# A change to a kernel

A Trainium2 kernel in raw Bass. Each change is traced through the code before it is run; then its result is given, and at the end why.

## The inputs

The reference program's inputs, by name, type and shape:

~~~text
x: float32 [1250, 1024]
src: int32 [21250]
dst: int32 [21250]
edge_weight: float32 [21250]
L0_gnn_bias: float32 [1024]
L0_ffn_enc_W: float32 [1024, 256]
L0_ffn_enc_b: float32 [256]
L0_ffn_s2c_W: float32 [256, 64]
L0_ffn_s2c_b: float32 [64]
L0_ffn_rW1: float32 [64, 64]
L0_ffn_rb1: float32 [64]
L0_ffn_rW2: float32 [64, 8]
L0_ffn_rb2: float32 [8]
L0_ffn_We1: float32 [8, 64, 128]
L0_ffn_be1: float32 [8, 128]
L0_ffn_We2: float32 [8, 128, 64]
L0_ffn_be2: float32 [8, 64]
L0_ffn_c2s_W: float32 [64, 256]
L0_ffn_c2s_b: float32 [256]
L0_ffn_dec_W: float32 [256, 1024]
L0_ffn_dec_b: float32 [1024]
L0_ffn_ln_g: float32 [1024]
L0_ffn_ln_b: float32 [1024]
L1_gnn_W: float32 [1024, 1024]
L1_gnn_b: float32 [1024]
L1_ffn_w_gate: float32 [384, 1024]
L1_ffn_w_up: float32 [384, 1024]
L1_ffn_w_down: float32 [1024, 384]
~~~

## The kernel

This version passes the check below. Parts that the changes do not touch are left out, as marked.

~~~python
from contextlib import ExitStack
import concourse.bass as bass
import numpy as np
from concourse import mybir
F32 = mybir.dt.float32
F32R = mybir.dt.float32r
BF16 = mybir.dt.bfloat16
F16 = mybir.dt.float16
U16 = mybir.dt.uint16
U32 = mybir.dt.uint32
I32 = mybir.dt.int32
ALU = mybir.AluOpType
ACT = mybir.ActivationFunctionType
AX = mybir.AxisListType
RMAX = bass.bass_isa.ReduceOp.max
N = 1250
D = 1024
E = 21250
P = 125
TILES = N // P
PAIRS = TILES // 2
ET = E // P
EH = ET // 2
WIN = 32
BLOCKS = 40
# ... lines 26 to 32 stand in the diff
QI = 384
QC = QI // 128
PAIR = 2 * P
EPS = 1e-5
X3_STEPS = 5
LAYER0 = ("gnn_bias", "ffn_enc_W", "ffn_enc_b", "ffn_s2c_W", "ffn_s2c_b", "ffn_rW1", "ffn_rb1", "ffn_rW2",
          "ffn_rb2", "ffn_We1", "ffn_be1", "ffn_We2", "ffn_be2", "ffn_c2s_W", "ffn_c2s_b", "ffn_dec_W",
          "ffn_dec_b", "ffn_ln_g", "ffn_ln_b")
STEPS = 15
MAGIC = 12582912.0
class Link:
    def __init__(self, eng, sem, base=0):
        self.eng, self.sem, self.base, self.n = eng, sem, base, 0
    def __call__(self, ins):
        self.step(ins)
        self.wait()
    def step(self, ins):
        ins.then_inc(self.sem, 1)
        self.n += 1
    def wait(self):
        self.eng.wait_ge(self.sem, self.base + self.n)
def sb(nc, ctx, name, shape, dt=F32):
    return ctx.enter_context(nc.sbuf_tensor(name, shape, dt))
def psum(nc, ctx, name, shape, dt=F32):
    return ctx.enter_context(nc.psum_tensor(name, shape, dt))
def sems(nc, ctx, *names):
    return [ctx.enter_context(nc.semaphore(n)) for n in names]
def build_matrices(nc, src, dst, weight, x, X, ident, WT, CT, dinv, deg_dram):
    with ExitStack() as ctx:
# ... lines 62 to 70 stand in the diff
        first = sb(nc, ctx, "first", [EH, BLOCKS + 4])
        ends = sb(nc, ctx, "ends", [EH, 4])
        touch = sb(nc, ctx, "touch", [EH, 2, BLOCKS])
        marks = sb(nc, ctx, "marks", [EH, 4, BLOCKS])
# ... lines 75 to 82 stand in the diff
        counts = sb(nc, ctx, "counts", [128, 2, N])
        deg = sb(nc, ctx, "deg", [P, TILES])
        mhalf = sb(nc, ctx, "mhalf", [P, TILES])
        held = sb(nc, ctx, "held", [1, 4])
# ... lines 87 to 96 stand in the diff
        dve_link, pool_link = sems(nc, ctx, "dve_link", "pool_link")
        weights_in = sems(nc, ctx, "weights_in")[0]
        def chunk_pairs(eng, body):
# ... lines 100 to 105 stand in the diff
            for tile, ap in ((dst_i, dst), (src_i, src)):
                sp.dma_start(tile[:, :, :], ap.rearrange("(h q k) -> q h k", h=2, k=P)).then_inc(edges_in, 16)
            sp.dma_start(rows[:, 2], weight.rearrange("(h q k) -> q h k", h=2, k=P)).then_inc(edges_in, 16)
            copied, summed, read = (sp.alloc_register(n) for n in ("copied", "summed", "read"))
            for register, value in ((copied, 3), (summed, 1), (read, 3)):
                sp.reg_mov(register, value)
            def body(g, with_w, last):
                for par in range(2):
                    for q in range(4):
                        sp.wait_ge(block_copied, copied)
                        if q == 0:
                            sp.wait_ge(w_summed, summed)
                            sp.wait_ge(turned, read)
                        lanes = slice(32 * q, 32 * q + 32)
                        sp.dma_start(counts[lanes, par], block_out[0:32, q]).then_inc(moved[par][q], 16)
                        if with_w:
                            for k in range(3):
                                sp.dma_start(parts[lanes, par, k], block_out[32 * k + 32:32 * k + 64, q, 0:D]
                                             ).then_inc(moved[par][q], 16)
                        sp.reg_add(copied, copied, 1)
                        if q == 3:
                            sp.reg_add(summed, summed, 1)
                            sp.reg_add(read, read, 3)
            chunk_pairs(sp, body)
            sp.dma_start(deg_dram.rearrange("(b p) -> p b", p=WIN), degrees[0:32, :],
                         allow_slow_non_contiguous=True).then_inc(deg_out, 16)
            sp.wait_ge(deg_out, 16)
            sp.dma_start(deg[:, :], deg_dram[0:N].rearrange("(t p) -> p t", p=P),
                         allow_slow_non_contiguous=True).then_inc(deg_in, 16)
            sp.wait_ge(deg_in, 16)
        @block.gpsimd
        def _(pool):
            pool.memset(ident[:, :], 0.0).then_inc(pool_link, 1)
            pool.wait_ge(pool_link, 1)
            pool.affine_select(out=ident[:, :], in_=ident[:, :], compare_op=ALU.not_equal, fill=1.0, base=0,
                               pattern=[[-1, 128]], channel_multiplier=1).then_inc(ident_ready, 1)
            pool.iota(iota_i[:, :], [[1, BLOCKS * WIN]], base=0, channel_multiplier=0).then_inc(iota_ready, 1)
            pool.iota(first_i[:, 0:BLOCKS], [[WIN, BLOCKS]], base=0, channel_multiplier=0).then_inc(iota_ready, 1)
            pool.iota(first_i[:, BLOCKS:BLOCKS + 2], [[EH, 2]], base=1, channel_multiplier=1).then_inc(iota_ready, 1)
            pool.iota(first_i[:, BLOCKS + 2:], [[-EH, 2]], base=ET, channel_multiplier=-1).then_inc(iota_ready, 1)
            pool.memset(mhalf[:, :], -0.5).then_inc(iota_ready, 1)
            pool.wait_ge(marks_ready, 1)
            pool.partition_all_reduce(most[:, :, :], marks[:, :, :], EH, RMAX).then_inc(most_ready, 1)
            def hold(k):
                pool.tensor_tensor(held[:, k:k + 1], mhalf[0:1, 0:1], mhalf[0:1, 0:1], ALU.add)
            with pool.Fori(0, WCH // 2) as g:
                for par in range(2):
                    for q in range(4):
                        pool.wait_ge(moved[par][q], 64 * g + 64)
                    hold(2 * par)
                    c = 2 * g + par
                    out = WT[:, bass.ds(c, 1), :].rearrange("p a d -> p (a d)")
                    pool.tensor_tensor(out, parts[:, par, 0], parts[:, par, 1], ALU.add).then_inc(loop_link, 1)
                    pool.wait_ge(loop_link, c + 1)
                    hold(2 * par + 1)
                    pool.tensor_tensor(out, out, parts[:, par, 2], ALU.add).then_inc(w_summed, 1)
            pool.wait_ge(deg_in, 16)
            pool.tensor_scalar(deg[:, :], deg[:, :], 1.0, None, ALU.add).then_inc(pool_link, 1)
            pool.wait_ge(pool_link, 2)
            pool.wait_ge(iota_ready, 5)
            pool.tensor_tensor(dinv[:, :], deg[:, :], mhalf[:, :], ALU.pow).then_inc(dinv_ready, 1)
        @block.vector
        def _(dve):
            link = Link(dve, dve_link)
            dve.wait_ge(edges_in, 48)
            dve.tensor_copy(rows[:, 0], dst_i[:, :, :]).then_inc(rows_ready, 1)
            dve.tensor_copy(rows[:, 1], src_i[:, :, :]).then_inc(rows_ready, 1)
            dve.wait_ge(iota_ready, 4)
            dve.tensor_copy(iota_h[:, :], iota_i[:, :]).then_inc(dve_link, 1)
            link.n += 1
            dve.wait_ge(rows_ready, 1)
            link(dve.tensor_reduce(ends[:, 0:2], rows[:, 0], AX.X, ALU.min))
            link(dve.tensor_reduce(ends[:, 2:4], rows[:, 0], AX.X, ALU.max))
            link(dve.tensor_copy(first[:, :], first_i[:, :]))
            link(dve.tensor_scalar(ends[:, 0:2], ends[:, 0:2], -float(WIN), None, ALU.add))
            for h in range(2):
                link(dve.tensor_scalar(touch[:, h], first[:, 0:BLOCKS], ends[:, h:h + 1], None, ALU.is_gt))
                link(dve.scalar_tensor_tensor(touch[:, h], first[:, 0:BLOCKS], ends[:, 2 + h:3 + h], touch[:, h],
                                              ALU.is_le, ALU.mult))
                link(dve.tensor_scalar(marks[:, h], touch[:, h], first[:, BLOCKS + h:BLOCKS + h + 1], None,
                                       ALU.mult))
                ins = dve.tensor_scalar(marks[:, 2 + h], touch[:, h], first[:, BLOCKS + 2 + h:BLOCKS + 3 + h],
                                        None, ALU.mult)
                if h == 0:
# ... lines 190 to 200 stand in the diff
            dve.wait_ge(most_ready, 1)
# ... lines 202 to 233 stand in the diff
                ins = dve.tensor_tensor(CT[0:P, j, P * j:P * j + P], CT[0:P, j, P * j:P * j + P], ident[0:P, 0:P], ALU.add)
            ins.then_inc(diag_ready, 1)
# ... lines 236 to 242 stand in the diff
            pe.wait_ge(edges_in, 48)
            pe.wait_ge(rows_ready, 2)
            pe.wait_ge(ident_ready, 1)
            for k in range(3):
                for h in range(2):
# ... lines 248 to 281 stand in the diff
                for k in range(3):
                    pe.wait_ge(evacuated, 6 * g + 3 * par + k + 1)
                    for j in range(4 * k, min(4 * k + 4, TILES)):
                        ins = pe.transpose(TP[(k + par) % 2][0:P, 128 * (j % 4):128 * (j % 4) + 128],
                                           counts[:, par, P * j:P * j + P], ident[:, :])
                    ins.then_inc(turned, 1)
            def body(g, with_w, last):
                got = 64 * g + 64 if with_w else 64 * g + 16
                for k in (2, 3, 4, 5):
                    build(g, k)
                turn(g, 0, got)
                for k in (6, 7) + (() if last else (8, 9)):
                    build(g, k)
                turn(g, 1, got)
            build(0, 0)
            build(0, 1)
            chunk_pairs(pe, body)
        @block.scalar
        def _(act):
            for t in range(TILES):
                act.dma_start(X[:, t], x[P * t:P * t + P, :]).then_inc(x_in, 16)
            def copy(g, k, last_pair=False):
                b, q = 8 * g + k, k % 4
                act.wait_ge(block_built, b + 1)
                if k >= 8:
                    act.wait_ge(moved[1][q], 64 * g + 64)
                elif k >= 4:
                    act.wait_ge(moved[0][q], 64 * g + (64 if not last_pair else 16))
                act.activation(block_out[:, q], B[k % 2][:, 0:N], ACT.Copy,
                               accum_out=degrees[:, bass.ds(b, 1)]).then_inc(block_copied, 1)
            def evacuate(g, par):
                for k in range(3):
                    j, m = 4 * k, min(4, TILES - 4 * k)
                    act.wait_ge(turned, 6 * g + 3 * par + k + 7)
                    act.activation(CT[0:P, j:j + m, bass.ds(128 * (2 * g + par), 128)],
                                   TP[(k + par) % 2][0:P, 0:128 * m].rearrange("p (j d) -> p j d", j=m),
                                   ACT.Copy).then_inc(evacuated, 1)
            def body(g, with_w, last):
                for k in (2, 3, 4, 5):
                    copy(g, k, last)
                evacuate(g, 0)
                for k in (6, 7) + (() if last else (8, 9)):
                    copy(g, k, last)
                evacuate(g, 1)
            copy(0, 0)
            copy(0, 1)
            chunk_pairs(act, body)
            act.wait_ge(x_in, 16 * TILES)
def wait_at(eng, sem, value, carrier):
    eng.wait_ge(sem, value)
    if not isinstance(value, int):
        eng.nop(nofuse=True)
class Steps:
    def __init__(self, eng, sem, base, carrier):
        self.eng, self.sem, self.base, self.carrier, self.n = eng, sem, base, carrier, 0
    def __call__(self, ins):
        ins.then_inc(self.sem, 1)
        self.n += 1
        wait_at(self.eng, self.sem, self.base + self.n, self.carrier)
def tile_of(X, i):
    return X[:, bass.ds(i, 1), :].rearrange("p a d -> p (a d)")
def layer0(nc, weights, X, ident, WT, scale4, shift4, dinv):
    (bias0, enc_W, enc_b, s2c_W, s2c_b, rW1, rb1, rW2, rb2, We1, be1, We2, be2, c2s_W, c2s_b,
     dec_W, dec_b, ln_g, ln_b) = weights
    with ExitStack() as ctx:
        encW = sb(nc, ctx, "encW", [128, KD, H1])
        decW = sb(nc, ctx, "decW", [128, 2, D])
        s2cW = sb(nc, ctx, "s2cW", [128, 2, M1])
        rW1s = sb(nc, ctx, "rW1s", [M1, M1])
        rW2s = sb(nc, ctx, "rW2s", [M1, EX])
        We1s = sb(nc, ctx, "We1s", [M1, EX, 128])
        We2s = sb(nc, ctx, "We2s", [128, EX, M1])
        c2sW = sb(nc, ctx, "c2sW", [M1, H1])
        encb = sb(nc, ctx, "encb", [128, 2])
        s2cb = sb(nc, ctx, "s2cb", [M1, 1])
        rb1s = sb(nc, ctx, "rb1s", [M1, 1])
        be1s = sb(nc, ctx, "be1s", [128, EX])
        c2sb = sb(nc, ctx, "c2sb", [128, 2])
        rb2r = sb(nc, ctx, "rb2r", [P, EX])
        be2r = sb(nc, ctx, "be2r", [P, EX * M1])
# ... lines 362 to 410 left out
        def pairs(eng, prologue, body):
            prologue()
            with eng.Fori(0, LAST) as p:
# ... lines 414 to 419 left out
        def _(sp):
# ... lines 421 to 424 left out
            def row(v, n):
                return v.rearrange("(a n) -> a n", a=1).broadcast_to([P, n])
# ... lines 427 to 448 left out
        def _(pe):
            hold = pe.alloc_register("pe_hold0")
            pe.reg_mov(hold, 0)
            for free, n in ((tr_free, 2), (y_free, 2), (dec_free, 2), (f_done[0], 1), (f_done[1], 1), (f_ready, 12)):
                pe.sem_inc(free, n)
            def turn(p, k):
                xn = (xn1, xn2)[k - 1]
                wait_at(pe, xn_ready[k - 1], p + 1, hold)
                for j in range(4):
                    wait_at(pe, tr_free, fill(p, k) + j + 1, hold)
                    for c in range(2):
                        for s in range(2):
                            at, f = PAIR * c + P * s, 128 * (2 * j + c)
                            ins = pe.transpose(TR[j % 2][:, at:at + P], xn[:, s, f:f + 128], ident[0:P, 0:P])
# ... lines 463 to 550 left out
        def _(act):
            hold = act.alloc_register("act_hold0")
            act.reg_mov(hold, 0)
# ... lines 554 to 567 left out
            def body(p, n):
# ... lines 569 to 594 left out
                for part in range(4):
                    wait_at(act, dec_free, 4 * p + part + 3, hold)
                    at = dec[:, part // 2, 512 * (part % 2):512 * (part % 2) + 512]
                    act.activation(at, at, ACT.Sigmoid).then_inc(dec_done, 1)
            pairs(act, prologue, body)
        @block.gpsimd
        def _(pool):
            hold = pool.alloc_register("pool_hold0")
            pool.reg_mov(hold, 0)
# ... lines 604 to 610 left out
            def first_norms(p):
                for k, vector, added in ((1, bias0r, x_biased), (2, lnbr, x_shifted)):
                    inverse_root(p, k).then_inc(rstd_ready[k - 1], 1)
                    wait_at(pool, xn_ready[k - 1], p + 1, hold)
                    for s in range(2):
                        t = tile_of(X, 2 * p + s)
                        ins = pool.tensor_tensor(t, t, vector[:, :], ALU.add)
                    ins.then_inc(added, 1)
            def body(p, n):
# ... lines 620 to 623 left out
                for s in range(2):
                    ins = pool.tensor_tensor(dec[:, s, :], dec[:, s, :], lngr[:, :], ALU.mult)
                ins.then_inc(gained, 1)
                inverse_root(p, 4).then_inc(pool_steps, 1)
                pool.tensor_scalar(nmean[:, :], mv[:, 3, :, 0], -1.0, None, ALU.mult).then_inc(pool_steps, 1)
                wait_at(pool, pool_steps, 3 * p + 2, hold)
                pool.tensor_tensor(scale4[:, bass.ds(2 * p, 2)], rstd[:, 3], dinv[:, bass.ds(2 * p, 2)], ALU.mult
                                   ).then_inc(pool_steps, 1)
                wait_at(pool, pool_steps, 3 * p + 3, hold)
                pool.tensor_tensor(shift4[:, bass.ds(2 * p, 2)], nmean[:, :], scale4[:, bass.ds(2 * p, 2)], ALU.mult
# ... lines 634 to 636 left out
        def _(dve):
            hold = dve.alloc_register("dve_hold0")
            dve.reg_mov(hold, 0)
# ... lines 640 to 644 left out
            def norm(step, p, k, rows):
# ... lines 646 to 653 left out
                dve.tensor_scalar(veps[:, k], mv[:, k, :, 1], EPS, None, ALU.add).then_inc(var_ready[k], 1)
            def apply(p, k, s, out, rows):
                return dve.tensor_scalar(out, rows, mv[:, k - 1, s, 0:1], rstd[:, k - 1, s:s + 1],
                                         ALU.subtract, ALU.mult)
# ... lines 658 to 666 left out
            def add_gnn(p, part):
# ... lines 668 to 672 left out
                return dve.tensor_tensor(t, Y[half][0:P, :], t, ALU.add).then_inc(y_free, 1)
# ... lines 674 to 685 left out
            def body(p, n):
# ... lines 687 to 692 left out
                dve.tensor_tensor(logits[:, :, :], f[0:P, 0:2 * EX].rearrange("p (s e) -> p s e", s=2),
                                  rb2r[:, :].unsqueeze(1).broadcast_to([P, 2, EX]), ALU.add).then_inc(f_done[1], 1)
# ... lines 695 to 701 left out
                dve.tensor_tensor(lead[:, :, 0], top8[:, :, 0], top8[:, :, 1], ALU.subtract)
                dve.tensor_tensor(lead[:, :, 1], top8[:, :, 1], top8[:, :, 0], ALU.subtract).then_inc(lead_ready, 1)
                step(dve.tensor_copy(top_f[:, :, :], top_i[:, :, :]))
                wait_at(dve, share_ready, p + 1, hold)
                for s in range(2):
                    for out, k in ((first, 0), (gates, 1)):
                        ins = dve.tensor_scalar(out[:, s], iota8[:, :], top_f[:, s, k:k + 1], share[:, s, k:k + 1],
                                                ALU.is_equal, ALU.mult)
                step(ins)
                step(dve.tensor_tensor(gates[:, :, :], gates[:, :, :], first[:, :, :], ALU.add))
                for s in range(2):
                    f = computed(p, 8 + s)
                    ins = dve.tensor_tensor(mixed[:, s], f[0:P, :], be2r[:, :], ALU.add).then_inc(f_done[s], 1)
                wait_at(dve, f_done[0], 6 * p + 4 + 2, hold)
                wait_at(dve, f_done[1], 6 * p + 4 + 2, hold)
                for s in range(2):
                    m = mixed[:, s].rearrange("p (e m) -> p e m", e=EX)
                    ins = dve.tensor_tensor(m, m, gates[:, s].unsqueeze(2).broadcast_to([P, EX, M1]), ALU.mult)
                step(ins)
                for s in range(2):
                    dve.tensor_reduce(moe[:, s], mixed[:, s].rearrange("p (e m) -> p m e", e=EX), AX.X, ALU.add
# ... lines 723 to 731 left out
                for part in range(4):
                    s, half = part // 2, part % 2
                    wait_at(dve, dec_ready, 4 * p + part + 1, hold)
                    dve.tensor_tensor(dec[:, s, 512 * half:512 * half + 512], DP[half][0:P, :],
                                      decbr[:, 512 * half:512 * half + 512], ALU.add).then_inc(dec_free, 1)
# ... lines 737 to 744 left out
                for s in range(2):
                    t = tile_of(X, 2 * p + s)
                    ins = dve.tensor_tensor(t, t, dec[:, s, :], ALU.add)
# ... lines 748 to 753 left out
def dequantise(dve, step, w, blocks, largest, scale, inverse):
    of_block = [128, blocks, 32]
    step(dve.tensor_reduce(largest, w, AX.X, ALU.max, apply_absolute_value=True))
    step(dve.tensor_scalar(scale, largest, 1.0 / 7.0, 1e-12, ALU.mult, ALU.max))
    step(dve.reciprocal(inverse, scale))
    step(dve.tensor_tensor(w, w, inverse.unsqueeze(2).broadcast_to(of_block), ALU.mult))
    step(dve.tensor_scalar(w, w, MAGIC, None, ALU.add))
    step(dve.tensor_scalar(w, w, -MAGIC, 7.0, ALU.add, ALU.min))
    step(dve.tensor_tensor(w, w, scale.unsqueeze(2).broadcast_to(of_block), ALU.mult))
def aggregate(nc, X, CT, W1, AG, scale4, shift4, w_layer1, w_gate, w_up):
    with ExitStack() as ctx:
        CTf = sb(nc, ctx, "CTf", [P, TILES, N])
# ... lines 766 to 783 left out
        def _(pool):
            for i in range(0, 2):
                ins = pool.tensor_copy(CTf[:, i, :], CT[0:P, i, 0:N])
            ins.then_inc(counts_ready, 1)
        @block.scalar
        def _(act):
            hold = None
            for i in range(2, 6):
                ins = act.activation(CTf[:, i, :], CT[0:P, i, 0:N], ACT.Copy)
            ins.then_inc(counts_ready, 1)
            with act.Fori(0, KD // 2) as g:
                for par in range(2):
                    f = 2 * g + par
                    wait_at(act, agg_ready, f + 3, hold)
                    act.activation(AG[:, bass.ds(f, 1), :].rearrange("p a n -> p (a n)"), A[par][:, 0:N], ACT.Copy
                                   ).then_inc(agg_done, 1)
        @block.vector
        def _(dve):
            hold = None
            def stage(f, par):
                x = X[:, :, bass.ds(128 * f, 128)]
                wait_at(dve, agg_ready, f + 1, hold)
                dve.tensor_tensor(staged[:, par], x, scale4[:, :].unsqueeze(2).broadcast_to([P, TILES, 128]),
                                  ALU.mult).then_inc(shifts, 1)
                wait_at(dve, shifts, f + 1, hold)
                dve.tensor_tensor(staged[:, par], staged[:, par],
                                  shift4[:, :].unsqueeze(2).broadcast_to([P, TILES, 128]), ALU.add
                                  ).then_inc(staged_ready, 1)
            for i in range(6, TILES):
                ins = dve.tensor_copy(CTf[:, i, :], CT[0:P, i, 0:N])
            ins.then_inc(counts_ready, 1)
            with dve.Fori(0, KD // 2) as g:
# ... lines 816 to 823 left out
        def _(pe):
            hold = None
            pe.sem_inc(agg_ready, 2)
            pe.sem_inc(agg_done, 2)
            pe.wait_ge(counts_ready, 3)
            with pe.Fori(0, KD // 2) as g:
                for par in range(2):
# ... lines 831 to 833 left out
                    for i in range(TILES):
                        for at in range(0, N, 512):
                            size = min(512, N - at)
                            ins = pe.matmul(A[par][:, at:at + size], staged[:, par, i, :], CTf[:, i, at:at + size],
                                            start=(i == 0), stop=(i == TILES - 1))
                    ins.then_inc(agg_ready, 1)
def layer1_gnn(nc, X, CT, W1, AG, ident, guT, wdT, dinv, scale5, shift5, largest, bias1, w_down):
    with ExitStack() as ctx:
# ... lines 842 to 863 left out
        def _(sp):
            sp.dma_start(wd[:, :, :], w_down.rearrange("(c p) k -> p c k", p=128)).then_inc(wd_in, 16)
            sp.dma_start(biasr[:, :], bias1.rearrange("(a n) -> a n", a=1).broadcast_to([P, D])).then_inc(bias_in, 16)
# ... lines 867 to 869 left out
        def _(pool):
# ... lines 871 to 873 left out
            def copy(i, s):
                pool.tensor_copy(agT[:, s], AG[:, :, bass.ds(P * i, P)]).then_inc(copied, 1)
            copy(0, 0)
            copy(1, 1)
            with pool.Fori(0, PAIRS) as g:
                wait_at(pool, var_ready, g + 1, None)
                pool.tensor_tensor(rstd[:, :], veps[:, :], mhalf[:, :], ALU.pow).then_inc(rstd_ready, 1)
                pool.tensor_scalar(nmean[:, :], mv[:, :, 0], -1.0, None, ALU.mult).then_inc(pool_steps, 1)
                wait_at(pool, pool_steps, 2 * g + 1, None)
                pool.tensor_copy(scale5[:, bass.ds(2 * g, 2)], rstd[:, :])
                pool.tensor_tensor(shift5[:, bass.ds(2 * g, 2)], nmean[:, :], rstd[:, :], ALU.mult
# ... lines 885 to 890 left out
        def _(pe):
            pe.sem_inc(tw_done, 2)
            pe.sem_inc(z_free, 4)
# ... lines 894 to 911 left out
            with pe.Fori(0, PAIRS) as g:
# ... lines 913 to 939 left out
        def _(dve):
            dve.wait_ge(wd_in, 16)
            step = Steps(dve, quant_steps, 0, None)
            for c in range(KD):
                dequantise(dve, step, wd[:, c].rearrange("p (b k) -> p b k", k=32), 12, wbig[:, 0], wbig[:, 1],
                           wbig[:, 2])
                dve.sem_inc(wd_ready, 1)
            dve.wait_ge(bias_in, 16)
            dve.wait_ge(zeroed, 2)
            with dve.Fori(0, PAIRS) as g:
                step = Steps(dve, x3_steps, X3_STEPS * g, None)
                for s in range(2):
                    for half in range(2):
                        part = 2 * s + half
                        wait_at(dve, z_ready, 4 * g + part + 1, None)
                        at = slice(512 * half, 512 * half + 512)
                        dve.scalar_tensor_tensor(z[:, s, at], Z[part][0:P, :], dinv[:, bass.ds(2 * g + s, 1)],
                                                 biasr[:, at], ALU.mult, ALU.add).then_inc(z_free, 1)
                wait_at(dve, z_free, 4 * g + 8, None)
                for s in range(2):
                    t = tile_of(X, 2 * g + s)
                    ins = dve.scalar_tensor_tensor(t, z[:, s], 0.0, t, ALU.max, ALU.add)
# ... lines 962 to 969 left out
                dve.tensor_scalar(veps[:, :], mv[:, :, 1], EPS, None, ALU.add).then_inc(var_ready, 1)
                wait_at(dve, rstd_ready, g + 1, None)
                for s in range(2):
                    ins = dve.tensor_scalar(z[:, s], tile_of(X, 2 * g + s), mv[:, s, 0:1], rstd[:, s:s + 1],
                                            ALU.subtract, ALU.mult)
                step(ins)
                ins = dve.tensor_reduce(largest[0:P, bass.ds(2 * g, 2)], z[:, :, :], AX.X, ALU.max,
# ... lines 977 to 980 left out
def quantised_ffn(nc, X, AG, guT, wdT, ident, scale5, shift5, largest, out):
    with ExitStack() as ctx:
# ... lines 983 to 988 left out
        coef = sb(nc, ctx, "coef5", [P, 2, TILES])
# ... lines 990 to 994 left out
        (steps, reduced, q_ready, tq_ready, tq_done, h_ready, h_done, sig_in, sig_out, down_ready, oq_ready,
         o_ready, o_done, stored, loop_steps, coef_ready, found) = sems(
            nc, ctx, "steps6", "reduced", "q_ready", "tq_ready", "tq_done", "h_ready6", "h_done", "sig_in",
            "sig_out", "down_ready", "oq_ready", "o_ready", "o_done", "stored", "loop_steps", "coef_ready", "found")
        G, U = AG[:, 0:QC], AG[:, QC:2 * QC]
        S = AG[:, 2 * QC:2 * QC + 2]
        block = ctx.enter_context(nc.Block())
        def scales(dve, step, a, n, factor=None):
            step(dve.tensor_scalar(sc[:, a:a + n], red[:, a:a + n], 1.0 / 32767.0, 1e-12, ALU.mult, ALU.max))
# ... lines 1004 to 1010 left out
        def _(dve):
# ... lines 1012 to 1015 left out
            for k, c in ((0, scale5), (1, shift5)):
                ins = dve.tensor_scalar(coef[:, k], c[:, :], sc[0:P, 8:9], None, ALU.mult)
            ins.then_inc(coef_ready, 1)
            dve.wait_ge(coef_ready, 1)
            with dve.Fori(0, PAIRS) as g:
                wait_at(dve, tq_ready, 4 * g + 4, None)
                lstep = Steps(dve, loop_steps, 2 * g, None)
                for s in range(2):
                    ins = dve.tensor_scalar(q[:, s], tile_of(X, 2 * g + s), coef[:, 0, bass.ds(2 * g + s, 1)],
                                            coef[:, 1, bass.ds(2 * g + s, 1)], ALU.mult, ALU.add)
                lstep(ins)
                for s in range(2):
                    ins = dve.tensor_scalar(q[:, s], q[:, s], MAGIC, None, ALU.add)
                lstep(ins)
                dve.tensor_scalar(q[:, :, :].rearrange("p s d -> p (s d)"), q[:, :, :].rearrange("p s d -> p (s d)"),
                                  -MAGIC, 32767.0, ALU.add, ALU.min).then_inc(q_ready, 1)
                wait_at(dve, h_done, 3 * g + 3 + 3, None)
                dve.tensor_reduce(big2[:, :, bass.ds(g, 1)],
                                  AG[:, 0:2 * QC, bass.ds(PAIR * g, PAIR)].rearrange("p (a m) n -> p a m n", a=2),
# ... lines 1035 to 1039 left out
            for c in range(QC):
                step(dve.tensor_scalar(G[:, c], G[:, c], sc[:, 9:10], MAGIC, ALU.mult, ALU.add))
                step(dve.tensor_scalar(G[:, c], G[:, c], -MAGIC, 32767.0, ALU.add, ALU.min))
                dve.tensor_scalar(G[:, c], G[:, c], sc[:, 1:2], None, ALU.mult).then_inc(sig_in, 1)
            for c in range(QC):
                step(dve.tensor_scalar(U[:, c], U[:, c], sc[:, 10:11], MAGIC, ALU.mult, ALU.add))
                step(dve.tensor_scalar(U[:, c], U[:, c], -MAGIC, 32767.0, ALU.add, ALU.min))
            for c in range(QC):
                dve.wait_ge(sig_out, c + 1)
                s = S[:, c % 2]
                step(dve.tensor_scalar(s, s, 65536.0, MAGIC, ALU.mult, ALU.add))
                step(dve.tensor_scalar(s, s, -MAGIC, 65535.0, ALU.add, ALU.min))
                dve.wait_ge(sig_in, QC)
                dve.scalar_tensor_tensor(G[:, c], s, 1.0 / 65536.0, G[:, c], ALU.mult, ALU.mult).then_inc(oq_ready, 1)
# ... lines 1054 to 1058 left out
            step(dve.tensor_tensor(sc[:, 5:6], sc[:, 3:4], sc[:, 2:3], ALU.mult))
            for c in range(QC):
                step(dve.tensor_scalar(G[:, c], G[:, c], sc[:, 11:12], MAGIC, ALU.mult, ALU.add))
                step(dve.tensor_scalar(G[:, c], G[:, c], -MAGIC, 32767.0, ALU.add, ALU.min))
                step(dve.tensor_tensor(G[:, c], G[:, c], U[:, c], ALU.mult))
                step(dve.tensor_reduce(big3[:, 1, c:c + 1], G[:, c], AX.X, ALU.max, apply_absolute_value=True))
            step(dve.tensor_reduce(big[:, 5:6], big3[:, 1], AX.X, ALU.max))
            dve.tensor_tensor(big[:, 4:5], big[:, 5:6], sc[:, 5:6], ALU.mult).then_inc(found, 1)
            dve.wait_ge(reduced, 4)
            scales(dve, step, 4, 1)
            step(dve.tensor_tensor(sc[:, 6:7], sc[:, 5:6], sc[:, 12:13], ALU.mult))
            with dve.Fori(0, PAIRS) as g:
                lstep = Steps(dve, loop_steps, 2 * PAIRS + g, None)
                lstep(dve.tensor_scalar(oq[:, 0], G[:, :, bass.ds(PAIR * g, PAIR)], sc[:, 6:7], MAGIC,
                                        ALU.mult, ALU.add))
                wait_at(dve, o_ready, 4 * g + 4, None)
                dve.tensor_scalar(oq[:, 1], oq[:, 0], -MAGIC, 32767.0, ALU.add, ALU.min).then_inc(oq_ready, 1)
                for part in range(4):
# ... lines 1077 to 1079 left out
                    dve.scalar_tensor_tensor(t, O[half][0:P, :], sc[0:P, 4:5], t, ALU.mult, ALU.add).then_inc(o_done, 1)
        @block.scalar
        def _(act):
            act.wait_ge(coef_ready, 1)
            with act.Fori(0, PAIRS) as g:
# ... lines 1085 to 1090 left out
                for j in range(QC):
                    wait_at(act, h_ready, 3 * g + j + 1 + 3, None)
                    act.activation(AG[:, 2 * j:2 * j + 2, bass.ds(PAIR * g, PAIR)],
# ... lines 1094 to 1101 left out
        def _(pe):
            for free, n in ((tq_done, 2), (tq_ready, 4), (h_done, 3), (h_ready, 3), (o_done, 2), (o_ready, 4)):
                pe.sem_inc(free, n)
            with pe.Fori(0, PAIRS) as g:
                wait_at(pe, q_ready, g + 1, None)
                for j in range(4):
                    wait_at(pe, tq_done, 4 * g + j + 1, None)
                    for c in range(2):
                        for s in range(2):
                            at, f = PAIR * c + P * s, 128 * (2 * j + c)
                            ins = pe.transpose(TQ[j % 2][:, at:at + P], q[:, s, f:f + 128], ident[0:P, 0:P])
# ... lines 1113 to 1122 left out
            with pe.Fori(0, PAIRS) as g:
# ... lines 1124 to 1132 left out
        def _(sp):
            with sp.Fori(0, PAIRS) as g:
                for s in range(2):
                    sp.wait_ge(o_done, 4 * g + 2 * s + 2 + 2)
                    sp.nop(nofuse=True)
                    sp.dma_start(out.rearrange("(t p) d -> p t d", p=P)[:, bass.ds(2 * g + s, 1), :],
                                 X[:, bass.ds(2 * g + s, 1), :]).then_inc(stored, 16)
            sp.wait_ge(stored, 16 * TILES)
def program(nc, a, out):
    with ExitStack() as top:
        ident = sb(nc, top, "ident", [128, 128])
        X = sb(nc, top, "X", [P, TILES, D])
        CT = sb(nc, top, "CT", [128, TILES, BLOCKS * WIN], U16)
# ... lines 1146 to 1149 left out
        deg_dram = nc.dram_tensor("deg_dram", (BLOCKS * WIN,), F32).ap()
        build_matrices(nc, a["src"], a["dst"], a["edge_weight"], a["x"], X, ident, WT, CT, dinv, deg_dram)
        layer0(nc, [a["L0_" + n] for n in LAYER0], X, ident, WT, scale4, shift4, dinv)
        AG = sb(nc, top, "AG", [128, KD, N])
# ... lines 1154 to 1159 left out
def kernel(**inputs):
# ... lines 1161 to 1166 left out
    out = nc.dram_tensor("out", (N, D), F32, kind="ExternalOutput").ap()
# ... lines 1168 to 1170 left out
~~~

## The check

Each version is built for the chip and then run in the instruction-level simulator with its race detector on. The run must end, and the outputs must be finite and agree with the reference within bounds. A version can fail by a data race, a semaphore race, a deadlock, NaN or inf, wrong values, a read of memory that it has not written, or a refusal by the build. The simulator fills memory that was never written with NaN and refuses most reads of bytes that still belong to an earlier tile.

## Change 1, to the kernel above

~~~diff
--- before.py
+++ after.py
@@ -26,7 +26,8 @@
 CHUNKS = 10
 WCH = D // 128
 KD = D // 128
-RING = 4
+ENDS = 4
+MIDDLE = 2
 H1 = 256
 M1 = 64
 EX = 8
@@ -62,9 +63,11 @@
         dst_i = sb(nc, ctx, "dst_i", [EH, 2, P], I32)
         src_i = sb(nc, ctx, "src_i", [EH, 2, P], I32)
         rows = sb(nc, ctx, "rows", [EH, 3, 2, P])
-        cols = sb(nc, ctx, "cols", [P, 3, ET])
-        coef = sb(nc, ctx, "coef", [P, ET, 4], BF16)
+        record = sb(nc, ctx, "record", [P, ET, 4])
+        coef = record[:, :, :].bitcast(BF16)[:, :, 4:8]
+        weights = sb(nc, ctx, "weights", [P, ET])
         rest = sb(nc, ctx, "rest", [P, 2, ET])
+        zeros = sb(nc, ctx, "zeros", [P, 128], BF16)
         iota_i = sb(nc, ctx, "iota_i", [P, BLOCKS * WIN], I32)
         iota_h = sb(nc, ctx, "iota_h", [P, BLOCKS * WIN], F16)
         first_i = sb(nc, ctx, "first_i", [EH, BLOCKS + 4], I32)
@@ -75,8 +78,8 @@
         most = sb(nc, ctx, "most", [EH, 4, BLOCKS])
         span = sb(nc, ctx, "span", [1, 2, BLOCKS])
         table = sb(nc, ctx, "table", [1, 2, BLOCKS], I32)
-        left = sb(nc, ctx, "left", [P, RING, 128], BF16)
-        right = sb(nc, ctx, "right", [P, RING, N], BF16)
+        left = sb(nc, ctx, "left", [P, ENDS + MIDDLE, 128], BF16)
+        right = sb(nc, ctx, "right", [P, ENDS + MIDDLE, N], BF16)
         block_out = sb(nc, ctx, "block_out", [128, 4, N])
         degrees = sb(nc, ctx, "degrees", [128, BLOCKS])
         parts = sb(nc, ctx, "parts", [128, 2, 3, D])
@@ -87,10 +90,11 @@
         B = [psum(nc, ctx, f"B{i}", [128, 3 * 512]) for i in range(2)]
         TP = [psum(nc, ctx, f"TP{i}", [128, 512]) for i in range(2)]
         (edges_in, rows_ready, iota_ready, ident_ready, cols_turned, cols_ready, coef_ready, marks_ready,
-         most_ready, table_ready, slot_free, pair_ready, block_built, block_copied, w_summed,
+         most_ready, table_ready, front_free, middle_free, back_free, front_ready, middle_ready, back_ready, block_built, block_copied, w_summed,
          turned, evacuated, loop_link, deg_out, deg_in, dinv_ready, x_in, diag_ready) = sems(
             nc, ctx, "edges_in", "rows_ready", "iota_ready", "ident_ready", "cols_turned", "cols_ready",
-            "coef_ready", "marks_ready", "most_ready", "table_ready", "slot_free", "pair_ready",
+            "coef_ready", "marks_ready", "most_ready", "table_ready", "front_free", "middle_free", "back_free",
+            "front_ready", "middle_ready", "back_ready",
             "block_built", "block_copied", "w_summed", "turned", "evacuated", "loop_link",
             "deg_out", "deg_in", "dinv_ready", "x_in", "diag_ready")
         moved = [sems(nc, ctx, *(f"moved{par}{q}" for q in range(4))) for par in range(2)]
@@ -100,6 +104,9 @@
             with eng.Fori(0, WCH // 2) as g:
                 body(g, True, False)
             body(WCH // 2, False, True)
+        def block_range(eng, b):
+            return (eng.value_load(table[0:1, 0, bass.ds(b, 1)], min_val=0, max_val=ET - ENDS),
+                    eng.value_load(table[0:1, 1, bass.ds(b, 1)], min_val=ENDS, max_val=ET))
         block = ctx.enter_context(nc.Block())
         @block.sync
         def _(sp):
@@ -190,11 +197,14 @@
                     link(ins)
             ins.then_inc(marks_ready, 1)
             dve.wait_ge(cols_turned, 1)
-            dve.tensor_copy(cols[:, :, :].rearrange("p a t -> p (a t)"), TP[0][0:P, 0:3 * ET]).then_inc(cols_ready, 1)
-            dve.memset(coef[:, :, 0], 1.0)
+            dve.tensor_copy(weights[:, :], TP[0][0:P, 2 * ET:3 * ET]).then_inc(cols_ready, 1)
+            for k in range(2):
+                dve.tensor_copy(record[:, :, k], TP[0][0:P, k * ET:k * ET + ET]).then_inc(cols_ready, 1)
+            dve.memset(coef[:, :, 0], 1.0).then_inc(coef_ready, 1)
+            dve.memset(zeros[:, :], 0.0).then_inc(coef_ready, 1)
             dve.wait_ge(cols_ready, 1)
-            link(dve.tensor_copy(coef[:, :, 1], cols[:, 2]))
-            link(dve.tensor_tensor(rest[:, 0], cols[:, 2], coef[:, :, 1], ALU.subtract))
+            link(dve.tensor_copy(coef[:, :, 1], weights[:, :]))
+            link(dve.tensor_tensor(rest[:, 0], weights[:, :], coef[:, :, 1], ALU.subtract))
             link(dve.tensor_copy(coef[:, :, 2], rest[:, 0]))
             link(dve.tensor_tensor(rest[:, 1], rest[:, 0], coef[:, :, 2], ALU.subtract))
             dve.tensor_copy(coef[:, :, 3], rest[:, 1]).then_inc(coef_ready, 1)
@@ -202,32 +212,39 @@
             link(dve.tensor_tensor(span[:, 1], most[0:1, 0], most[0:1, 1], ALU.max))
             link(dve.tensor_tensor(span[:, 0], most[0:1, 2], most[0:1, 3], ALU.max))
             link(dve.tensor_scalar(span[:, 0], span[:, 0], -1.0, float(ET), ALU.mult, ALU.add))
-            link(dve.tensor_scalar(span[:, 0], span[:, 0], float(ET - 3), None, ALU.min))
-            link(dve.scalar_tensor_tensor(span[:, 1], span[:, 0], 3.0, span[:, 1], ALU.add, ALU.max))
+            link(dve.tensor_scalar(span[:, 0], span[:, 0], float(ET - ENDS), None, ALU.min))
+            link(dve.scalar_tensor_tensor(span[:, 1], span[:, 0], float(ENDS), span[:, 1], ALU.add, ALU.max))
             dve.tensor_copy(table[:, :, :], span[:, :, :]).then_inc(table_ready, 1)
             dve.wait_ge(table_ready, 1)
-            dve.wait_ge(coef_ready, 1)
-            done = dve.alloc_register("onehots_made")
-            dve.reg_mov(done, 0)
+            dve.wait_ge(coef_ready, 3)
+            dve.wait_ge(cols_ready, 3)
+            made = dve.alloc_register("middles_made")
+            dve.reg_mov(made, 0)
+            def one_hots(b, slot, t):
+                dve.scalar_tensor_tensor(
+                    left[:, slot, :].rearrange("p a (k d) -> p (a k) d", k=4),
+                    iota_h[:, bass.ds(WIN * b, WIN)].unsqueeze(1).broadcast_to([P, 4, WIN]),
+                    record[:, bass.ds(t, 1), 0:1].rearrange("p a k -> p (a k)"),
+                    coef[:, bass.ds(t, 1), :].rearrange("p a k -> p (a k)").unsqueeze(2).broadcast_to([P, 4, WIN]),
+                    ALU.is_equal, ALU.mult)
+                return dve.tensor_scalar(right[:, slot, :].rearrange("p a d -> p (a d)"), iota_h[:, 0:N],
+                                         record[:, bass.ds(t, 1), 1:2].rearrange("p a k -> p (a k)"), None,
+                                         ALU.is_equal)
             def body(g, with_w, last):
                 for k in range(8):
                     b = 8 * g + k
-                    lo = dve.value_load(table[0:1, 0, bass.ds(b, 1)], min_val=0, max_val=ET - 3)
-                    hi = dve.value_load(table[0:1, 1, bass.ds(b, 1)], min_val=3, max_val=ET)
-                    with dve.Fori(lo, hi) as t:
-                        n = dve.snap(done, min_val=0, max_val=BLOCKS * ET)
-                        slot = n % RING
-                        dve.wait_ge(slot_free, n + 1)
-                        dve.scalar_tensor_tensor(
-                            left[:, bass.ds(slot, 1), :].rearrange("p a (k d) -> p (a k) d", k=4),
-                            iota_h[:, bass.ds(WIN * b, WIN)].unsqueeze(1).broadcast_to([P, 4, WIN]),
-                            cols[:, 0, bass.ds(t, 1)],
-                            coef[:, bass.ds(t, 1), :].rearrange("p a k -> p (a k)").unsqueeze(2).broadcast_to([P, 4, WIN]),
-                            ALU.is_equal, ALU.mult)
-                        dve.tensor_scalar(right[:, bass.ds(slot, 1), :].rearrange("p a d -> p (a d)"),
-                                          iota_h[:, 0:N], cols[:, 1, bass.ds(t, 1)], None,
-                                          ALU.is_equal).then_inc(pair_ready, 1)
-                        dve.reg_add(done, done, 1)
+                    lo, hi = block_range(dve, b)
+                    dve.wait_ge(front_free, b + 1)
+                    one_hots(b, slice(0, 1), lo)
+                    one_hots(b, slice(1, 2), lo + 1).then_inc(front_ready, 1)
+                    with dve.Fori(lo + 2, hi - 2) as t:
+                        n = dve.snap(made, min_val=0, max_val=BLOCKS * ET)
+                        dve.wait_ge(middle_free, n + 1)
+                        one_hots(b, bass.ds(n % MIDDLE + ENDS, 1), t).then_inc(middle_ready, 1)
+                        dve.reg_add(made, made, 1)
+                    dve.wait_ge(back_free, b + 1)
+                    one_hots(b, slice(2, 3), hi - 2)
+                    one_hots(b, slice(3, 4), hi - 1).then_inc(back_ready, 1)
             chunk_pairs(dve, body)
             for j in range(TILES):
                 dve.wait_ge(evacuated, 3 * CHUNKS + 2)
@@ -236,7 +253,9 @@
             dve.wait_ge(diag_ready, 1)
         @block.tensor
         def _(pe):
-            pe.sem_inc(slot_free, RING)
+            pe.sem_inc(front_free, 1)
+            pe.sem_inc(middle_free, MIDDLE)
+            pe.sem_inc(back_free, 1)
             for free in (block_copied, evacuated, w_summed):
                 pe.sem_inc(free, 2)
             pe.sem_inc(turned, 6)
@@ -248,34 +267,35 @@
                     at = (2 * k + h) * EH
                     ins = pe.transpose(TP[0][0:P, at:at + EH], rows[:, k, h], ident[0:EH, 0:EH])
             ins.then_inc(cols_turned, 1)
-            pe.wait_ge(cols_ready, 1)
+            pe.wait_ge(cols_ready, 3)
+            pe.wait_ge(coef_ready, 2)
             pe.wait_ge(table_ready, 1)
-            used = pe.alloc_register("onehots_used")
+            used = pe.alloc_register("middles_used")
             pe.reg_mov(used, 0)
-            def one_hot_products(out, start, stop):
-                n = pe.snap(used, min_val=0, max_val=BLOCKS * ET)
-                slot = n % RING
-                pe.wait_ge(pair_ready, n + 1)
-                lhs = left[:, bass.ds(slot, 1), :].rearrange("p a d -> p (a d)")
+            def products(out, slot, start=False, stop=False):
+                lhs = left[:, slot, :].rearrange("p a d -> p (a d)")
                 for at in range(0, N, 512):
                     size = min(512, N - at)
                     ins = pe.matmul(out[:, at:at + size], lhs,
-                                    right[:, bass.ds(slot, 1), at:at + size].rearrange("p a d -> p (a d)"),
-                                    start=start, stop=stop)
-                ins.then_inc(slot_free, 1)
-                if stop:
-                    pe.matmul(out[:, 1535:1536], coef[:, 0:32, :].rearrange("p t k -> p (t k)"),
-                              coef[:, 0, 0:1], start=True, stop=True).then_inc(block_built, 1)
-                pe.reg_add(used, used, 1)
+                                    right[:, slot, at:at + size].rearrange("p a d -> p (a d)"), start=start, stop=stop)
+                return ins
             def build(g, k):
-                b = 8 * g + k
+                b, out = 8 * g + k, B[k % 2]
+                lo, hi = block_range(pe, b)
                 pe.wait_ge(block_copied, b + 1)
-                lo = pe.value_load(table[0:1, 0, bass.ds(b, 1)], min_val=0, max_val=ET - 3)
-                hi = pe.value_load(table[0:1, 1, bass.ds(b, 1)], min_val=3, max_val=ET)
-                one_hot_products(B[k % 2], True, False)
-                with pe.Fori(lo + 1, hi - 1) as t:
-                    one_hot_products(B[k % 2], False, False)
-                one_hot_products(B[k % 2], False, True)
+                pe.wait_ge(front_ready, b + 1)
+                products(out, slice(0, 1), start=True)
+                products(out, slice(1, 2)).then_inc(front_free, 1)
+                with pe.Fori(lo + 2, hi - 2):
+                    n = pe.snap(used, min_val=0, max_val=BLOCKS * ET)
+                    pe.wait_ge(middle_ready, n + 1)
+                    products(out, bass.ds(n % MIDDLE + ENDS, 1)).then_inc(middle_free, 1)
+                    pe.reg_add(used, used, 1)
+                pe.wait_ge(back_ready, b + 1)
+                products(out, slice(2, 3))
+                products(out, slice(3, 4), stop=True).then_inc(back_free, 1)
+                pe.matmul(out[:, 1535:1536], zeros[:, :], zeros[:, 0:1], start=True, stop=True
+                          ).then_inc(block_built, 1)
             def turn(g, par, per):
                 for q in range(4):
                     pe.wait_ge(moved[par][q], per)
~~~

### Trace

1. The diff in order.
 - Constants: `RING` goes; `ENDS = 4` and `MIDDLE = 2` arrive.
 - Buffers: `cols` and the old `coef` are replaced by `record` [125,170,4] fp32, with `coef` a bf16 view of it, plus `weights` and `zeros`.
 - `left` and `right` grow from 4 to 6 slots.
 - Semaphores: `slot_free` and `pair_ready` become free/ready pairs for front, middle and back.
 - `block_range` loads lo and hi from `table` with new bounds.
 - Vector preparation: three copies out of `TP[0]`, two memsets, and new counts on `cols_ready` and `coef_ready`.
 - `span` clamps change from 3 to `ENDS`.
 - Vector body: front in slots 0,1, middle loop in 4,5, back in 2,3.
 - Tensor engine: new credits, new waits, `products`, `build`, and a dummy matmul from `zeros`.

2. Does the bf16 view overlap the two fp32 columns? One record is 16 bytes. `record[:, :, k]`, k=0,1, writes bytes 0-7. The bitcast gives 8 bf16 per record, and `[:, :, 4:8]` is bytes 8-15. Record 169 ends at 170*16 = 2720, the row's end. fp32 starts are multiples of 4 and bf16 starts are multiples of 2. No byte is shared.

3. Who fills each name before its first read? `TP[0]` holds 3*170 = 510 columns: rows k=0 (dst) at 0, k=1 (src) at 170, k=2 (weight) at 340. `weights` takes `2 * ET:3 * ET`, which is right. `record` column 0 is dst and column 1 is src, matching their uses as the left and right comparands. The three copies raise `cols_ready` to 3. `dve.wait_ge(cols_ready, 1)` guards only `weights`, and the first increment belongs to that copy. The queue is strict FIFO, so a later increment cannot replace it. `record` is read after `dve.wait_ge(cols_ready, 3)`.

4. `coef_ready`: memset of column 0 gives 1, memset of `zeros` gives 2, and the last coefficient copy gives 3. The Vector engine waits for 3; columns 1 and 2 are closed by `link`. The tensor engine waits for 2, which needs the `zeros` memset. Could 2 be met by the third copy without that memset? All three increments come from one FIFO engine in that order, so no. The tensor engine never reads `coef` directly now, so 2 is enough for it.

5. Is reuse of `TP[0]` by `turn` safe? The tensor engine passes `pe.wait_ge(cols_ready, 3)` before any build or turn, so all three reads are finished. Had the old value 1 stayed, the copies for k=0,1 would be exposed; it did not stay.

6. The span. The largest mark of the second kind is 170 minus the first touched tile, so lo is that tile, or 170 when nothing touches, then clamped to at most 166. hi is the larger of lo+4 and last touched+1, at most 170. The bounds [0,166] and [4,170] agree. Tiles lo, lo+1, [lo+2, hi-2), hi-2, hi-1 are each taken once where the middle range is not empty. Example lo=10, hi=16: 10,11 | 12,13 | 14,15. Example lo=166, hi=170: 166,167 | an empty range | 168,169. Extra tiles contain no dst in the block, so `is_equal` gives zeros.

7. The second example has an empty middle, which the old loops never had: the old tensor loop `Fori(lo + 1, hi - 1)` ran at least once. Is it reached? Assuming dst is sorted, as the contiguous range favours, block 39 covers nodes 1248 and 1249, with about 34 edges in one or two tiles of 125. Its range is therefore clamped to 166..170, an empty middle range on both engines. If `Fori` tested only at its bottom, tile 168 would be counted twice there. The Trainium skill does not say how a register-bounded `Fori` tests its bound. Nothing printed shows such a bottom test; this stays the chief uncertainty.

8. Front slots by hand. `pe.sem_inc(front_free, 1)`. b=0: the wait for 1 passes, slots 0,1 are written, and `front_ready` becomes 1 on the last `tensor_scalar`. The tensor engine waits for 1, runs six matmuls, and the sixth sets `front_free` to 2. b=1 waits for 2. b=39 waits for 40 = 1+39. The earlier writes and reads carry no increment. FIFO covers the Vector side, and the Trainium skill's TensorE page says matmuls start and complete in program order. Closed.

9. Middle slots: credits 2. n=0 waits for 1 (slot 4), n=1 for 2 (slot 5), n=2 for 3, meaning the tensor engine finished n=0, back in slot 4. `n % MIDDLE + ENDS` lies in 4..5 of 6. `made` and `used` advance over the same table bounds, so they agree across blocks, including through the `Fori` over g, because they are registers.

10. Back slots: the same arithmetic in slots 2,3. Can front b+1 overwrite something the tensor engine still reads as back b? The slots are disjoint.

11. A cycle? The Vector order is front, middle, back; the tensor order is front, middle, back, then turns. Front b+1 needs only front b consumed. The tensor engine stops on `block_copied`, which has credits 2; b=2 waits for 3, copy 0. ACT needs `block_built`, and sync needs copies and turns as before. The Vector engine merely stalls while the tensor engine turns. No new edge points from the tensor engine to later Vector work.

12. PSUM. `start=True` falls on slot 0's matmuls, one per bank (0-511, 512-1023, 1024-1249); the next tiles add. The dummy writes column 1535 in the third bank with `start=True`. By the Trainium skill's PSUM page this clears bits and not data, and the group there has already ended. ACT reads `0:N` only, after `block_built` from the dummy, so neither sums nor bank access are disturbed.

13. Operands. `zeros[:, :]` is 125x128 bf16 and the moving operand 125x1, legal. `record[:, bass.ds(t, 1), 0:1]` flattens to [125,1] fp32 as pointer scalar; `coef` stays the bf16 second tensor. All SBUF inputs start at partition 0, so no quadrant mismatch arises. The indices hi-1 <= 169 and lo+1 <= 167 stay inside 170.

14. Space. Growth is 3656-3400+512+5000 = 5768 bytes per partition. The named buffers of this stage sum to about 91.7 kB, with `ident`, `X` and `CT` 67 kB. `WT`'s declaration is left out; as fp32 of 8x1024 it would be 32.8 kB. That is about 191.5 kB against about 208 KiB, leaving ample room.

15. Weighing. Every handshake closes with exact counts, and the tile partition covers each tile once where the middle range is not empty. The riskiest access is the rewriting of slots 0 and 1 for the next block, closed by `dve.wait_ge(front_free, b + 1)` against the increment on the last front matmul. The residual doubt is the empty middle loop of step 7, which would give wrong values if it ran once on a tile that holds edges of the block. The forecast is a pass.

Verdict before the run: it passes the check (chance of passing: 77 in 100).

### Result

The version passed the check.

## Why change 1 passed

A near version failed with a data race:

~~~text
RaceCondition: Single-core race (core 0)
WRITE(left) without proper synchronization with prior op READ(left) which is PE instruction #22, but this WRITE is only synchronized with PE instructions through #12.
Prior Instruction I-3265 :  PE Matmult out=[dt.float32@B0_set+1535:[[1536, 128], [1, 1]]] in=[dt.bfloat16@right_set:[[7500, 125], [1, 1]], dt.bfloat16@left_set:[[768, 125], [1, 128]]] start_tensor_calc=True stop_tensor_calc=True tile_size=(128, 128) tile_position=(0, 0)  update:S[block_built]++1
[cut]
~~~

From that version to this one:

~~~diff
--- before.py
+++ after.py
@@ -68,4 +68,5 @@
         weights = sb(nc, ctx, "weights", [P, ET])
         rest = sb(nc, ctx, "rest", [P, 2, ET])
+        zeros = sb(nc, ctx, "zeros", [P, 128], BF16)
         iota_i = sb(nc, ctx, "iota_i", [P, BLOCKS * WIN], I32)
         iota_h = sb(nc, ctx, "iota_h", [P, BLOCKS * WIN], F16)
@@ -201,4 +202,5 @@
                 dve.tensor_copy(record[:, :, k], TP[0][0:P, k * ET:k * ET + ET]).then_inc(cols_ready, 1)
             dve.memset(coef[:, :, 0], 1.0).then_inc(coef_ready, 1)
+            dve.memset(zeros[:, :], 0.0).then_inc(coef_ready, 1)
             dve.wait_ge(cols_ready, 1)
             link(dve.tensor_copy(coef[:, :, 1], weights[:, :]))
@@ -215,5 +217,5 @@
             dve.tensor_copy(table[:, :, :], span[:, :, :]).then_inc(table_ready, 1)
             dve.wait_ge(table_ready, 1)
-            dve.wait_ge(coef_ready, 2)
+            dve.wait_ge(coef_ready, 3)
             dve.wait_ge(cols_ready, 3)
             made = dve.alloc_register("middles_made")
@@ -267,4 +269,5 @@
             ins.then_inc(cols_turned, 1)
             pe.wait_ge(cols_ready, 3)
+            pe.wait_ge(coef_ready, 2)
             pe.wait_ge(table_ready, 1)
             used = pe.alloc_register("middles_used")
@@ -292,5 +295,5 @@
                 products(out, slice(2, 3))
                 products(out, slice(3, 4), stop=True).then_inc(back_free, 1)
-                pe.matmul(out[:, 1535:1536], left[:, 0, :], right[:, 0, 0:1], start=True, stop=True
+                pe.matmul(out[:, 1535:1536], zeros[:, :], zeros[:, 0:1], start=True, stop=True
                           ).then_inc(block_built, 1)
             def turn(g, par, per):
~~~

The weakest point is the reuse of slot 0 of `left` and `right`. `front_free` rises on the last front matmul. The Vector engine may then pass `dve.wait_ge(front_free, b + 1)` for the next block while the tensor engine is still in the middle loop, the back slots or the closing dummy matmul.

In the near version that dummy read `left[:, 0, :]` and `right[:, 0, 0:1]`, after the credit had been given. The message names this read: I-3265 has output `B0_set+1535`, inputs `left_set` and `right_set`, and `update:S[block_built]++1`. The write to `left` is ordered only through PE instruction #12, while the read is #22. The writer is cut from the message; likely it is the front `scalar_tensor_tensor` of a later block.

Here the line is `pe.matmul(out[:, 1535:1536], zeros[:, :], zeros[:, 0:1], ...)`. `zeros` is written once, by the memset, and `pe.wait_ge(coef_ready, 2)` orders that write before the read. Nothing rewrites it, and since the dummy no longer reads slot 0, every read of slot 0 stands at or before the `front_free` increment.

The rule, from the message and the code: a credit frees a slot only if it rises on or after the slot's last read. The overview skill page likewise calls unsynchronised access a real hazard; the near version on a chip is not run.

The trace in hindsight. The forecast was right. Step 8 with step 4 decided it, but the trace never says that the dummy must not read slot 0 after `front_free`; step 12 looks only at its PSUM output.

Step 5 is false in "Had the old value 1 stayed, the copies for k=0,1 would be exposed". `turn` writes `TP` only after builds that wait on `front_ready`, and that rises after `dve.wait_ge(cols_ready, 3)`. All three copies would still be ordered.

The pass does not settle step 7's doubt: by step 6 a second pass over a tile that contains no dst in the block would add only zeros. That an empty middle occurs rests there on assumed sorted `dst`. Step 14 guessed the unprinted `WT`; the build's acceptance settles space.

To carry over. When one slot credit is split into several, list every later read of each slot, closing dummy matmuls included, and check that none follows the increment that frees it.
